# A change to a kernel

A Trainium2 kernel in Tile. Each change is traced through the code before it is run; then its result is given, and at the end why.

## The kernel

This version passes the check below. Lines that stand in the diff are not repeated here, as marked.

~~~python
from contextlib import ExitStack
import concourse.bass as bass
import concourse.tile as tile
from concourse import mybir
from concourse.bass import ts
from concourse.masks import make_identity
from concourse._compat import with_exitstack
F32 = mybir.dt.float32
BF16 = mybir.dt.bfloat16
U8 = mybir.dt.uint8
AF = mybir.ActivationFunctionType
ALU = mybir.AluOpType
AX = mybir.AxisListType
PSUM = bass.MemoryType.PSUM
P = 128
FMAX = 3.4028234663852886e38
MAGIC = 12582912.0
LN_EPS = 1e-5
RMS_EPS = 1e-8
QUANT_EPS = 1e-5
@with_exitstack
def kernel_body(
    ctx: ExitStack,
    tc: tile.TileContext,
    x: bass.AP,
    latent_ctx: bass.AP,
    mask: bass.AP,
    ln_x_g: bass.AP,
    ln_x_b: bass.AP,
    ln_l_g: bass.AP,
    ln_l_b: bass.AP,
    q_gamma: bass.AP,
    k_gamma: bass.AP,
    w_q: bass.AP,
    w_kv: bass.AP,
    w_out: bass.AP,
    b_out: bass.AP,
    w1: bass.AP,
    conv_w: bass.AP,
    conv_b: bass.AP,
    w2: bass.AP,
    out: bass.AP,
):
    nc = tc.nc
    _, NL, D = x.shape
    NX = latent_ctx.shape[1]
    DH = q_gamma.shape[0]
    H = D // DH
    NPAIR = H * DH // P
# ... lines 50 to 79 stand in the diff
    w2T = const.tile([P, NH, D], BF16, name="w2T")
# ... lines 81 to 112 stand in the diff
            groups.append((False, a, n // P, P) if n >= P else (False, a, 1, n))
        order = [0] + list(range(NL // 512, len(groups))) + list(range(1, NL // 512))
        groups = [groups[i] for i in order]
        toks = {}
        def load(i):
            latent, t0, nb, rows = groups[i]
            t = pw.tile([P, 4, D], F32, tag="tok", name="tok", bufs=3)
            if latent:
                nc.sync.dma_start(t, x_t[:, t0 // P : t0 // P + 4, :])
            else:
                nc.sync.dma_start(
                    t[:rows, :nb, :],
                    latent_ctx[0, t0 : t0 + nb * rows, :].rearrange("(b p) d -> p b d", p=rows),
                )
            toks[i] = t
        load(0)
        load(1)
        def column(name, src):
            t = pro.tile([P, ND], F32, name=name)
            nc.scalar.dma_start(t, src.rearrange("(c p) -> p c", p=P))
            return t
        def head_column(name, src):
            t = pro.tile([P, 1], F32, name=name)
            for i in range(P // DH):
                nc.scalar.dma_start(t[i * DH : (i + 1) * DH, :], src.rearrange("(d o) -> d o", o=1))
            return t
        lg, lb = column("lg", ln_l_g), column("lb", ln_l_b)
        wkv_sb = pro.tile([P, ND, 2 * D], F32, name="wkv_sb")
        nc.scalar.dma_start(wkv_sb, w_kv.rearrange("(c p) o -> p c o", p=P))
        wq_sb = pro.tile([P, ND, D], F32, name="wq_sb")
# ... lines 143 to 151 stand in the diff
        if NX % P:
# ... lines 153 to 165 stand in the diff
            st = pw.tile([P, 4, 6], F32, tag="st", name="st")
            mv = pw.tile([P, 4, 2], F32, tag="mv", name="mv")
            rs = pw.tile([P, 4], F32, tag="rs", name="rs")
# ... lines 169 to 183 stand in the diff
        feats = {}
        def to_features(i):
            latent, _, nb, rows = groups[i]
            g, b_ = (lg, lb) if latent else (xg, xb)
# ... lines 188 to 239 stand in the diff
                        kv[:rows, b, :], feat[:, c, c0 + b * rows : c0 + (b + 1) * rows],
# ... lines 241 to 300 stand in the diff
        for i in range(n):
# ... lines 302 to 407 stand in the diff
                for c in range(ND):
# ... lines 409 to 466 stand in the diff
            for a in range(NH):
                nc.tensor.transpose(tp[:, ts(a, P)], wi[:, a, ts(c, P)], ident16)
            nc.scalar.copy(w1T[:, c, :], tp)
        def transpose_w2(box, hf):
            wi = box["wi"].rearrange("p (a d) -> p a d", a=ND)
            tp = bank("tw2", [P, NH // 2, D], BF16)
            for i in range(NH // 2):
                for a in range(ND):
                    nc.tensor.transpose(
# ... lines 476 to 521 stand in the diff
        box = {}
        def hidden(c):
            ph = ps_h.tile([P, 2, 512], F32, tag="ph", name="ph")
            for j in range(2):
                for k in range(ND):
                    nc.tensor.matmul(
                        ph[:, j, : G + 2], w1T[:, k, ts(c + j, P)], xq_all[:, k, t0 : t0 + G + 2],
                        start=(k == 0), stop=(k == ND - 1),
                    )
            h = fp.tile([P, 2, G + 2], F32, tag="h", name="h", bufs=3)
            nc.vector.tensor_tensor(
                h, ph[:, :, : G + 2],
                ib_all[:, t0 : t0 + G + 2].unsqueeze(1).to_broadcast([P, 2, G + 2]), ALU.mult,
            )
            side = fp.tile([P, 2, G], F32, tag="side", name="side", bufs=3)
            for j in range(2):
                nc.scalar.activation(
                    t[:, c + j, :], h[:, j, 1 : G + 1], AF.Identity,
                    bias=cb_sb[:, c + j : c + j + 1], scale=cw_sb[:, c + j, 1:2],
                )
                nc.scalar.activation(
                    side[:, j, :], h[:, j, 0:G], AF.Copy, scale=cw_sb[:, c + j, 0:1]
                )
                nc.vector.scalar_tensor_tensor(
                    t[:, c + j, :], h[:, j, 2 : G + 2], cw_sb[:, c + j, 2:3], t[:, c + j, :],
                    ALU.mult, ALU.add,
                )
            nc.gpsimd.tensor_tensor(side, side, t[:, c : c + 2, :], ALU.add)
            nc.scalar.activation(t[:, c : c + 2, :], side, AF.Silu)
        def absmax():
            ac = fp.tile([P, G], F32, tag="ac", name="ac")
            nc.vector.tensor_reduce(
                ac, t.rearrange("p c t -> p t c"), AX.X, ALU.max, apply_absolute_value=True
            )
            tp = ps_f.tile([P, QPG, P], F32, tag="small", name="tpa")
            for i in range(QPG):
# ... lines 558 to 564 stand in the diff
            nc.scalar.copy(box["sb"], tb.rearrange("p i t -> p (i t)"))
        def rounding(c):
            half = t[:, ts(c, NH // 2), :]
            eng = nc.gpsimd if c == 0 else nc.vector
            eng.tensor_tensor(
                half, half, box["sb"].unsqueeze(1).to_broadcast([P, NH // 2, G]), ALU.mult
            )
            if "hq" not in box:
                box["hq"] = fp.tile([P, NH, G], BF16, tag="hq", name="hq")
            nc.vector.tensor_scalar(
                box["hq"][:, ts(c, NH // 2), :], half, MAGIC, -MAGIC, ALU.add, ALU.add
            )
        def product(i):
            qb = g * QPG + i
            py = ps_f.tile([P, D], F32, tag="py", name="py")
            for c in range(NH):
                nc.tensor.matmul(
                    py, box["hq"][:, c, ts(i, P)], w2T[:, c, :], start=(c == 0), stop=(c == NH - 1)
# ... lines 583 to 589 stand in the diff
        return first, [absmax, lambda: (rounding(1), rounding(0)), lambda: (product(0), product(1))]
    rest = []
    for g in range(NG):
        first, new = feed_forward(g)
        first[0]()
        for k, step in enumerate(first[1:]):
            if rest:
                rest.pop(0)()
            step()
        rest = new
    for step in rest:
        step()
_INS = [
    'x', 'ctx_1024', 'mask_BxS2_bk0',
    'L0_xattn_ln_x_g', 'L0_xattn_ln_x_b', 'L0_xattn_ln_l_g', 'L0_xattn_ln_l_b',
    'L0_xattn_q_gamma', 'L0_xattn_k_gamma', 'L0_xattn_W_q', 'L0_xattn_W_kv', 'L0_xattn_W_out',
    'L0_xattn_b_out', 'L0_ffn_w1', 'L0_ffn_conv_w', 'L0_ffn_conv_b', 'L0_ffn_w2',
]
_OUTS = [((1, 2048, 256), 'float32')]
def kernel(**inputs):
    import numpy as _np
    import concourse.bacc as _bacc
    import concourse.tile as _tile
    from concourse import mybir as _mybir
    from concourse.bass_utils import run_bass_kernel_spmd as _run
    nc = _bacc.Bacc("TRN2", target_bir_lowering=False, num_devices=1)
    arrays, args = {}, []
    for name in _INS:
        a = _np.ascontiguousarray(inputs[name])
        arrays[f"in_{name}_dram"] = a
        args.append(nc.dram_tensor(f"in_{name}_dram", a.shape, _mybir.dt.from_np(a.dtype), kind="ExternalInput").ap())
    for i, (shape, dtype) in enumerate(_OUTS):
        dt = _mybir.dt.from_np(_np.dtype(dtype))
        args.append(nc.dram_tensor(f"out_{i}_dram", shape, dt, kind="ExternalOutput").ap())
    with _tile.TileContext(nc) as tc:
        kernel_body(tc, *args)
    r = _run(nc, [arrays], core_ids=[0])
    got = tuple(r.results[0][f"out_{i}_dram"] for i in range(len(_OUTS)))
    return got[0]
~~~

## The check

Each version is built for the chip and then run in the instruction-level simulator with its race detector on. The run must end, and the outputs must be finite and agree with the reference within bounds. A version can fail by a data race, a semaphore race, a deadlock, NaN or inf, wrong values, a read of memory that it has not written, or a refusal by the build. The simulator fills memory that was never written with NaN and refuses most reads of bytes that still belong to an earlier tile. Tile gives a tile its slot at its first write; tiles of one tag take their slots in the order in which the code first writes them, while other ready work may be reordered; a deadlock over slots is found when the kernel is built.

## Change 1, to the kernel above

~~~diff
--- before.py
+++ after.py
@@ -50,30 +50,39 @@
     ND = D // P
     HID = w1.shape[0]
     NH = HID // P
-    NK = NX + NL
     NQB = NL // P
     G = 256
     QPG = G // P
     NG = NL // G
+    QW = 512
+    NU = NL // QW
+    NSUB = QW // P
+    assert QW == 512 and NSUB * D == NPAIR * QW
     assert D == 256 and NPAIR == 2 and NL % 512 == 0
     x_t = x.rearrange("o (n p) d -> p (o n) d", p=P)
     out_t = out.rearrange("o (n p) d -> p (o n) d", p=P)
-    xblocks = [(i * P, min(P, NX - i * P)) for i in range((NX + P - 1) // P)]
-    kblocks = xblocks + [(NX + i * P, P) for i in range(NL // P)]
+    NCB = (NX + P - 1) // P
+    NLB = NL // P
+    NKB = NCB + NLB
+    NK = NKB * P
     const = ctx.enter_context(tc.tile_pool(name="const", bufs=1))
+    sm = ctx.enter_context(tc.tile_pool(name="sm", bufs=4))
     ident = const.tile([P, P], F32, name="ident")
     make_identity(nc, ident)
     ident16 = const.tile([P, P], BF16, name="ident16")
     nc.vector.tensor_copy(ident16, ident)
     ones = const.tile([P, P], F32, name="ones")
     nc.gpsimd.memset(ones, 1.0)
-    neg_half = const.tile([P, 4], F32, name="neg_half")
-    nc.gpsimd.memset(neg_half, -0.5)
-    pos_half = const.tile([P, 2 * H], F32, name="pos_half")
-    nc.gpsimd.memset(pos_half, 0.5)
-    maskc = const.tile([P, len(xblocks)], F32, name="maskc")
     ones16 = const.tile([P, P], BF16, name="ones16")
     nc.vector.memset(ones16, 1.0)
+    neg_half = const.tile([P, 2 * H], F32, name="neg_half")
+    nc.gpsimd.memset(neg_half, -0.5)
+    def inverse_root(x, floor, op, rows, shape):
+        nc.gpsimd.tensor_scalar(x, x, floor, None, op)
+        e = neg_half[:rows, : shape[-1]] if len(shape) == 1 else neg_half[
+            :rows, : shape[0] * shape[1]
+        ].rearrange("p (a b) -> p a b", a=shape[0])
+        nc.gpsimd.tensor_tensor(x, x, e, ALU.pow)
     wo_sb = const.tile([P, ND, D], F32, name="wo_sb")
     bo_sb = const.tile([P, D], F32, name="bo_sb")
     w1T = const.tile([P, ND, HID], BF16, name="w1T")
@@ -81,32 +90,64 @@
     cw_sb = const.tile([P, NH, 3], F32, name="cw_sb")
     cb_sb = const.tile([P, NH], F32, name="cb_sb")
     w_mean = const.tile([P, 2], F32, name="w_mean")
+    maskc = const.tile([P, NCB], F32, name="maskc")
     xq_all = const.tile([P, ND, NL + 2], BF16, name="xq_all")
-    ib_all = const.tile([P, NL + 2], F32, name="ib_all")
-    x1_all = const.tile([P, NQB, D], F32, name="x1_all")
+    units1 = const.tile([P, NQB], F32, name="units1")
     for edge in (0, NL + 1):
         nc.gpsimd.memset(xq_all[:, :, edge : edge + 1], 0.0)
-        nc.gpsimd.memset(ib_all[:, edge : edge + 1], 0.0)
-    def rsqrt_eps(dst, var, n, rows=P):
-        nc.gpsimd.tensor_scalar(dst, var, LN_EPS, None, ALU.add)
-        nc.gpsimd.tensor_tensor(dst, dst, neg_half[:rows, :n], ALU.pow)
-    sm = ctx.enter_context(tc.tile_pool(name="sm", bufs=4))
+    q_un = [const.tile([P, NPAIR * QW], F32, name=f"q_un{g}") for g in range(NU)]
+    qT = [t.rearrange("p (j q) -> p j q", j=NPAIR) for t in q_un]
+    x1 = [q_un[qb // NSUB].rearrange("p (s d) -> p s d", d=D)[:, qb % NSUB, :] for qb in range(NQB)]
+    NC = QW // 32
+    sel = const.tile([P, NC], F32, name="sel")
+    nc.vector.tensor_copy(sel, ident[:, 0:NC])
+    for base in (32, 80, 112):
+        nc.vector.tensor_tensor(sel, sel, ident[:, base : base + NC], ALU.add)
+    second = const.tile([P, 1], F32, name="second")
+    nc.vector.memset(second, 0.0)
+    for base in (32, 96):
+        nc.vector.memset(second[base : base + 32, :], -1.0)
     att = ExitStack()
     keys = att.enter_context(tc.tile_pool(name="keys", bufs=1))
     kT = keys.tile([P, NPAIR, NK], F32, name="kT")
-    qT = keys.tile([P, NPAIR, NL], F32, name="qT")
-    v_sb = keys.tile([P, len(kblocks), D], F32, name="v_sb")
-    maskb = keys.tile([P, NX], F32, name="maskb")
-    wts = att.enter_context(tc.tile_pool(name="wts", bufs=1))
-    w1_sb = wts.tile([P, NH, D], F32, name="w1_sb")
-    w2_sb = wts.tile([P, ND, HID], F32, name="w2_sb")
-    with tc.tile_pool(name="pro", bufs=1) as pro, tc.tile_pool(
-        name="pw", bufs=2
-    ) as pw, tc.tile_pool(name="ps_kv", bufs=2, space=PSUM) as ps_kv, tc.tile_pool(
-        name="ps_p", bufs=4, space=PSUM
-    ) as ps_p:
-        def bank(name, shape, dtype=F32):
-            return ps_p.tile(shape, dtype, tag="bank", name=name)
+    v_sb = keys.tile([P, NKB, D], F32, name="v_sb")
+    if NX % P:
+        nc.gpsimd.memset(kT[:, :, NX : NCB * P], 0.0)
+        nc.gpsimd.memset(v_sb[:, NCB - 1, :], 0.0)
+    ring = att.enter_context(tc.tile_pool(name="ring", bufs=NCB + 1))
+    mxp = att.enter_context(tc.tile_pool(name="mxp", bufs=2))
+    ps_b = att.enter_context(tc.tile_pool(name="ps_b", bufs=3, space=PSUM))
+    ps_o = att.enter_context(tc.tile_pool(name="ps_o", bufs=1, space=PSUM))
+    ps_1 = att.enter_context(tc.tile_pool(name="ps_1", bufs=1, space=PSUM))
+    def big(name):
+        return ps_b.tile([P, 2, 512], F32, tag="big", name=name)
+    def bank(name, shape, dtype=F32):
+        return ps_1.tile(shape, dtype, tag="bank", name=name)
+    def halves(hh):
+        return slice(hh * DH, (hh + 1) * DH)
+    units = [(g, pr) for g in range(NU) for pr in range(NPAIR)]
+    mxs, staged = {}, {}
+    def raw_scores(u, j, st, start=True):
+        g, pr = units[u]
+        for hh in range(2):
+            nc.tensor.matmul(
+                st[:, hh, :], kT[halves(hh), pr, ts(j, P)], qT[g][halves(hh), pr, :],
+                start=start, stop=True,
+            )
+    def look_ahead(u, j):
+        if u not in mxs:
+            mxs[u] = mxp.tile([P, 2, NC, NKB], F32, tag="mxs", name="mxs")
+        st = big("sa")
+        raw_scores(u, j, st)
+        if j < NCB:
+            sg = ring.tile([P, 2, QW], F32, tag="sg", name="sg")
+            nc.scalar.activation(sg, st, AF.Identity, bias=maskc[:, j : j + 1])
+            staged[u, j] = st = sg
+        nc.vector.tensor_reduce(
+            mxs[u][:, :, :, j], st.rearrange("p h (c i) -> p h c i", i=32), AX.X, ALU.max,
+            apply_transpose=True,
+        )
+    with tc.tile_pool(name="pro", bufs=1) as pro, tc.tile_pool(name="pw", bufs=2) as pw:
         groups = [(True, a, 4, P) for a in range(0, NL, 512)]
         for a in range(0, NX, 512):
             n = min(512, NX - a)
@@ -143,9 +184,7 @@
         nc.scalar.dma_start(wq_sb, w_q.rearrange("(c p) o -> p c o", p=P))
         kg, qg = head_column("kg", k_gamma), head_column("qg", q_gamma)
         xg, xb = column("xg", ln_x_g), column("xb", ln_x_b)
-        mask8 = pro.tile([P, NX], U8, name="mask8")
-        nc.scalar.dma_start(mask8, mask.to_broadcast([P, NX]))
-        mask8c = pro.tile([P, len(xblocks)], U8, name="mask8c")
+        mask8c = pro.tile([P, NCB], U8, name="mask8c")
         nc.gpsimd.memset(mask8c, 0)
         full = NX // P
         nc.scalar.dma_start(mask8c[:, :full], mask[0, : full * P].rearrange("(j p) -> p j", p=P))
@@ -153,13 +192,10 @@
             nc.scalar.dma_start(
                 mask8c[: NX % P, full : full + 1], mask[0, full * P :].rearrange("(p o) -> p o", o=1)
             )
-        nc.sync.dma_start(w1_sb, w1.rearrange("(a p) d -> p a d", p=P))
-        nc.sync.dma_start(w2_sb, w2.rearrange("(a p) d -> p a d", p=P))
         nc.sync.dma_start(wo_sb, w_out.rearrange("(c p) o -> p c o", p=P))
         nc.sync.dma_start(bo_sb, b_out.rearrange("(o d) -> o d", o=1).to_broadcast([P, D]))
         nc.sync.dma_start(cw_sb, conv_w.rearrange("(c p) o k -> p c (o k)", p=P))
         nc.sync.dma_start(cb_sb, conv_b.rearrange("(c p) -> p c", p=P))
-        nc.vector.tensor_scalar(qg, qg, DH ** -0.5, None, ALU.mult)
         def normalize(i):
             latent, _, nb, rows = groups[i]
             t = toks[i]
@@ -169,15 +205,15 @@
             for b in range(nb):
                 nc.vector.bn_stats(st[:rows, b, :], t[:rows, b, :])
                 nc.vector.bn_aggr(mv[:rows, b, :], st[:rows, b, :])
-            rsqrt_eps(rs[:rows, :nb], mv[:rows, :nb, 1], nb, rows)
+            r, v = rs[:rows, :nb], mv[:rows, :nb, 1]
             if latent:
-                r2 = pw.tile([P, 4], F32, tag="r2", name="r2")
-                nc.gpsimd.tensor_tensor(r2, rs, rs, ALU.mult)
-                nc.gpsimd.tensor_tensor(r2, r2, mv[:, :, 1], ALU.mult)
-                rsqrt_eps(r2, r2, 4)
-                nc.gpsimd.tensor_tensor(rs, rs, r2, ALU.mult)
+                nc.vector.tensor_scalar(r, v, 1.0 + LN_EPS, None, ALU.mult)
+                inverse_root(r, LN_EPS * LN_EPS, ALU.add, rows, (nb,))
+            else:
+                nc.vector.tensor_copy(r, v)
+                inverse_root(r, LN_EPS, ALU.add, rows, (nb,))
             for b in range(nb):
-                nc.gpsimd.tensor_scalar(
+                nc.vector.tensor_scalar(
                     t[:rows, b, :], t[:rows, b, :], mv[:rows, b, 0:1], rs[:rows, b : b + 1],
                     ALU.subtract, ALU.mult,
                 )
@@ -188,52 +224,50 @@
             n = nb * rows
             t = toks.pop(i)
             feats[i] = pw.tile([P, ND, 512], F32, tag="feat", name="feat")
+            tp = big("tp")
             for c in range(ND):
-                tp = bank("tp", [P, 512])
                 for b in range(nb):
                     nc.tensor.transpose(
-                        tp[:, b * rows : (b + 1) * rows], t[:rows, b, ts(c, P)], ident[:rows, :rows]
+                        tp[:, c, b * rows : (b + 1) * rows], t[:rows, b, ts(c, P)],
+                        ident[:rows, :rows],
                     )
                 nc.scalar.activation(
-                    feats[i][:, c, :n], tp[:, :n], AF.Identity,
+                    feats[i][:, c, :n], tp[:, c, :n], AF.Identity,
                     bias=b_[:, c : c + 1], scale=g[:, c : c + 1],
                 )
-        def inverse_rms(src, nb, rows):
+        later = []
+        def head_norm(src, nb, rows, gamma, dst, then):
+            raw = pw.tile([P, 2, D], F32, tag="raw", name="raw", bufs=4)
             sq = pw.tile([P, 2, D], F32, tag="sq", name="sq")
-            ss = pw.tile([P, 2, H], F32, tag="ss", name="ss", bufs=3)
+            ss = pw.tile([P, 2, H], F32, tag="ss", name="ss", bufs=4)
             nc.scalar.activation(sq[:rows, :nb, :], src, AF.Square, scale=DH ** -0.5)
+            nc.scalar.copy(raw[:rows, :nb, :], src)
             nc.vector.tensor_reduce(
                 ss[:rows, :nb, :], sq[:rows, :nb, :].rearrange("p b (h d) -> p b h d", d=DH),
                 AX.X, ALU.add,
             )
-            s = ss[:rows, :nb, :].rearrange("p b h -> p (b h)")
-            nc.gpsimd.tensor_tensor(s, s, pos_half[:rows, : nb * H], ALU.pow)
-            nc.vector.tensor_scalar(s, s, RMS_EPS, None, ALU.max)
-            nc.vector.reciprocal(s, s)
-            return ss
-        later = []
-        def head_norm(src, nb, rows, gamma, dst, col, done=None):
-            ss = inverse_rms(src, nb, rows)
+            s = ss[:rows, :nb, :]
+            inverse_root(s, RMS_EPS * RMS_EPS, ALU.max, rows, (nb, H))
             def finish():
-                nn = pw.tile([P, 2, H, DH], F32, tag="nn", name="nn")
+                nn = pw.tile([P, 2, D], F32, tag="nn", name="nn")
                 nc.vector.tensor_tensor(
-                    nn[:rows, :nb], src.rearrange("p b (h d) -> p b h d", d=DH),
-                    ss[:rows, :nb, :].unsqueeze(3).to_broadcast([rows, nb, H, DH]), ALU.mult,
-                )
-                tp = bank("tph", [P, NPAIR, 2 * P])
+                    nn[:rows, :nb, :].rearrange("p b (h d) -> p b h d", d=DH),
+                    raw[:rows, :nb, :].rearrange("p b (h d) -> p b h d", d=DH),
+                    s.unsqueeze(3).to_broadcast([rows, nb, H, DH]), ALU.mult,
+                )
+                tp = ps_o.tile([P, NPAIR, 2 * P], F32, tag="ot", name="tph")
                 for b in range(nb):
-                    nf = nn[:rows, b].rearrange("p h d -> p (h d)")
                     for j in range(NPAIR):
                         nc.tensor.transpose(
-                            tp[:, j, b * rows : (b + 1) * rows], nf[:, ts(j, P)], ident[:rows, :rows]
+                            tp[:, j, b * rows : (b + 1) * rows], nn[:rows, b, ts(j, P)],
+                            ident[:rows, :rows],
                         )
-                n = nb * rows
-                nc.scalar.activation(
-                    dst[:, :, col : col + n], tp[:, :, :n], AF.Copy, scale=gamma
-                )
+                nc.scalar.activation(dst, tp[:, :, : nb * rows], AF.Copy, scale=gamma)
+                then()
             later.append(finish)
+        ready = []
         def project_kv(j, nb, rows, feat, c0):
-            kv = ps_kv.tile([P, 2, 2 * D], F32, tag="kv", name="kv")
+            kv = big("kv")
             for b in range(nb):
                 for c in range(ND):
                     nc.tensor.matmul(
@@ -241,60 +275,65 @@
                         wkv_sb[:, c, :], start=(c == 0), stop=(c == ND - 1),
                     )
             nc.scalar.copy(v_sb[:rows, j : j + nb, :], kv[:rows, :nb, D:])
-            head_norm(kv[:rows, :nb, :D], nb, rows, kg, kT, kblocks[j][0])
+            head_norm(
+                kv[:rows, :nb, :D], nb, rows, kg, kT[:, :, j * P : j * P + nb * rows],
+                lambda: ready.extend(range(j, j + nb)),
+            )
         def project_q(qb, feat, c0):
-            qp = ps_kv.tile([P, 2, 2 * D], F32, tag="kv", name="qp")
+            qp = bank("qp", [P, 2, D])
             for b in range(2):
                 for c in range(ND):
                     nc.tensor.matmul(
-                        qp[:, b, :D], feat[:, c, c0 + b * P : c0 + (b + 1) * P], wq_sb[:, c, :],
+                        qp[:, b, :], feat[:, c, c0 + b * P : c0 + (b + 1) * P], wq_sb[:, c, :],
                         start=(c == 0), stop=(c == ND - 1),
                     )
-            head_norm(qp[:, :, :D], 2, P, qg, qT, qb * P)
+            g, s = divmod(qb, NSUB)
+            head_norm(qp, 2, P, qg, qT[g][:, :, s * P : (s + 2) * P], lambda: None)
         def parts(i):
             latent, t0, nb, rows = groups[i]
             feat = feats.pop(i)
+            if latent:
+                for b in range(0, nb, 2):
+                    yield lambda b=b: project_q(t0 // P + b, feat, b * P)
             for b in range(0, nb, 2):
                 n = min(2, nb - b)
-                j = t0 // P + b + (len(xblocks) if latent else 0)
+                j = t0 // P + b + (NCB if latent else 0)
                 yield lambda j=j, n=n, b=b: project_kv(j, n, rows, feat, b * P)
-                if latent:
-                    yield lambda b=b: project_q(t0 // P + b, feat, b * P)
         normalize(0)
+        nc.vector.tensor_scalar(qg, qg, DH ** -0.5, None, ALU.mult)
         to_features(0)
         normalize(1)
-        nc.vector.tensor_scalar(maskb, mask8, FMAX, -FMAX, ALU.mult, ALU.add)
         nc.vector.tensor_scalar(maskc, mask8c, FMAX, -FMAX, ALU.mult, ALU.add)
         for i in range(len(groups)):
             if i + 2 < len(groups):
                 load(i + 2)
             for n, part in enumerate(parts(i)):
                 part()
-                if len(later) > 1:
-                    later.pop(0)()
                 if n == 0 and i + 1 < len(groups):
                     to_features(i + 1)
                     if i + 2 < len(groups):
                         normalize(i + 2)
-        while later:
-            later.pop(0)()
-    QW = 512
-    NU = NL // QW
-    NSUB = QW // P
+                if len(later) > 2:
+                    later.pop(0)()
+                for _ in range(min(2, len(ready))):
+                    look_ahead(0, ready.pop(0))
+        while later or ready:
+            if later:
+                later.pop(0)()
+            if ready:
+                look_ahead(0, ready.pop(0))
     tasks = []
     def run_tasks(n):
         for _ in range(min(n, len(tasks))):
             tasks.pop(0)()
-    def quant_scales(amax, i, n):
+    def quant_scales(amax, n):
         nc.vector.tensor_scalar(amax, amax, QUANT_EPS, None, ALU.max)
         sc = sm.tile([P, QPG], F32, tag="qsc", name="qsc")
         nc.vector.reciprocal(sc[:, :n], amax)
         nc.vector.tensor_scalar(sc[:, :n], sc[:, :n], 127.0, None, ALU.mult)
-        unit = sm.tile([P, QPG], F32, tag="unit", name="unit", bufs=6)
-        nc.vector.tensor_scalar(
-            unit[:, :n], amax, w_mean[:, i : i + 1], 1.0 / 127.0, ALU.mult, ALU.mult
-        )
-        return sc, unit
+        return sc
+    def product_units(amax, i):
+        nc.vector.tensor_scalar(amax, amax, w_mean[:, i : i + 1], 1.0 / 127.0, ALU.mult, ALU.mult)
     def broadcast_rows(tp, cols):
         n = cols.shape[1]
         cm = sm.tile([P, QPG, P], F32, tag="cm", name="cm", bufs=2)
@@ -302,106 +341,83 @@
             nc.gpsimd.tensor_scalar(cm[:, i, :], ones, cols[:, i : i + 1], None, ALU.mult)
             nc.tensor.transpose(tp[:, i, :], cm[:, i, :], ident)
     with att:
-        wk = att.enter_context(tc.tile_pool(name="wk", bufs=2))
+        wk = att.enter_context(tc.tile_pool(name="wk", bufs=1))
         ptp = att.enter_context(tc.tile_pool(name="ptp", bufs=4))
         acp = att.enter_context(tc.tile_pool(name="acp", bufs=2))
-        ps_t = att.enter_context(tc.tile_pool(name="ps_t", bufs=2, space=PSUM))
-        ps_o = att.enter_context(tc.tile_pool(name="ps_o", bufs=1, space=PSUM))
-        ps_1 = att.enter_context(tc.tile_pool(name="ps_1", bufs=3, space=PSUM))
-        def bank(name, shape, dtype=F32):
-            return ps_1.tile(shape, dtype, tag="bank", name=name)
-        spans = [(a, min(512, NX - a), True) for a in range(0, NX, 512)]
-        spans += [(NX + a, 512, False) for a in range(0, NL, 512)]
-        units = [(g, pr) for g in range(NU) for pr in range(NPAIR)]
-        def halves(hh):
-            return slice(hh * DH, (hh + 1) * DH)
-        packs = [keys.tile([P, NSUB, 2, DH], BF16, name=f"pack{i}") for i in range(2)]
-        for pk in packs:
-            nc.vector.memset(pk, 0.0)
-        def max_steps(u):
-            g, pr = units[u]
-            pk = packs[u % 2]
-            for sub in range(NSUB):
-                qb = g * NSUB + sub
-                mx = sm.tile([P, 2, len(spans)], F32, tag="mx", name="mx")
-                for i, (k0, n, masked) in enumerate(spans):
-                    scs = [bank(f"sc{hh}", [P, 512]) for hh in range(2)]
-                    for hh in range(2):
-                        nc.tensor.matmul(
-                            scs[hh][:, :n], qT[halves(hh), pr, ts(qb, P)],
-                            kT[halves(hh), pr, k0 : k0 + n], start=True, stop=True,
-                        )
-                    for hh in range(2):
-                        if masked:
-                            junk = wk.tile([P, 512], F32, tag="junk", name="junk")
-                            nc.vector.tensor_tensor_reduce(
-                                out=junk[:, :n], in0=scs[hh][:, :n], in1=maskb[:, k0 : k0 + n],
-                                scale=1.0, scalar=-FMAX, op0=ALU.add, op1=ALU.max,
-                                accum_out=mx[:, hh, i : i + 1],
-                            )
-                        else:
-                            nc.vector.tensor_reduce(
-                                mx[:, hh, i : i + 1], scs[hh][:, :n], AX.X, ALU.max
-                            )
-                    if i == len(spans) - 1:
-                        nm = sm.tile([P, 2], F32, tag="nm", name="nm")
-                        nc.vector.tensor_reduce(nm, mx, AX.X, ALU.max, negate=True)
-                        nc.vector.tensor_copy(pk[:, sub, :, 0], nm)
-                        nc.vector.tensor_tensor(
-                            pk[:, sub, :, 1], nm, pk[:, sub, :, 0], ALU.subtract
-                        )
-                    yield
-        def max_rows(u):
-            pk = packs[u % 2]
-            tp = bank("tpm", [P, NSUB, P], BF16)
-            for sub in range(NSUB):
-                nc.tensor.transpose(
-                    tp[:, sub, :], pk[:, sub, :, :].rearrange("p a b -> p (a b)"), ident16
-                )
-            mrow = wk.tile([P, QW], BF16, tag="mrow", name="mrow")
-            nc.scalar.copy(mrow, tp.rearrange("p a b -> p (a b)"))
-            return mrow
-        def scores_t(u, j, mrow):
-            g, pr = units[u]
-            k0, rows = kblocks[j]
-            st = ps_t.tile([P, 2, QW], F32, tag="st", name="st")
+        shifts = {}
+        def column_maxima(u):
+            m1 = sm.tile([P, 2 * NC], F32, tag="m1", name="m1", bufs=2)
+            nc.vector.tensor_reduce(
+                m1, mxs.pop(u).rearrange("p h c j -> p (h c) j"), AX.X, ALU.max
+            )
+            m4 = sm.tile([P, 4, 2 * NC], F32, tag="m4", name="m4", bufs=2)
+            nc.vector.tensor_copy(m4, m1.unsqueeze(1).to_broadcast([P, 4, 2 * NC]))
+            return m4
+        def row_maxima(m4):
+            tp = bank("tpm", [P, P])
+            nc.tensor.transpose(tp, m4.rearrange("p a b -> p (a b)"), ident)
+            nm = sm.tile([P, 32], F32, tag="nm", name="nm", bufs=2)
+            nc.vector.tensor_reduce(
+                nm, tp.rearrange("p (a i) -> p i a", a=4), AX.X, ALU.max, negate=True
+            )
+            hi = sm.tile([P, 32], BF16, tag="hi", name="hi", bufs=2)
+            nc.vector.tensor_copy(hi, nm)
+            val = sm.tile([P, 32], F32, tag="val", name="val", bufs=2)
+            nc.vector.scalar_tensor_tensor(val, hi, second, nm, ALU.mult, ALU.add)
+            rows = wk.tile([P, NC, 32], BF16, tag="rows", name="rows", bufs=2)
+            nc.vector.tensor_tensor(
+                rows, val.unsqueeze(1).to_broadcast([P, NC, 32]),
+                sel.unsqueeze(2).to_broadcast([P, NC, 32]), ALU.mult,
+            )
+            return rows.rearrange("p c i -> p (c i)")
+        def shift(st, rows, stop):
             for hh in range(2):
                 nc.tensor.matmul(
-                    st[:rows, hh, :], ones16[halves(hh), :rows], mrow[halves(hh), :],
-                    start=True, stop=False,
-                )
-            for hh in range(2):
-                nc.tensor.matmul(
-                    st[:rows, hh, :], kT[halves(hh), pr, k0 : k0 + rows],
-                    qT[halves(hh), pr, ts(g, QW)], start=False, stop=True,
-                )
+                    st[:, hh, :], ones16[halves(hh), :], rows[halves(hh), :], start=True, stop=stop
+                )
+        def spread_shift(u, rows):
+            st = big("sh")
+            shift(st, rows, True)
+            nb = wk.tile([P, 2, QW], F32, tag="nb", name="nb")
+            nc.scalar.copy(nb, st)
+            shifts[u] = (rows, nb)
+        def probabilities(u, j):
+            rows, nb = shifts[u]
             pt = ptp.tile([P, 2, QW], F32, tag="pt", name="pt")
-            if j < len(xblocks):
-                nc.scalar.activation(pt[:rows], st[:rows], AF.Exp, bias=maskc[:rows, j : j + 1])
+            if (u, j) in staged:
+                st = staged.pop((u, j))
+                nc.vector.tensor_tensor(st, st, nb, ALU.add)
             else:
-                nc.scalar.activation(pt[:rows], st[:rows], AF.Exp)
+                st = big("st")
+                shift(st, rows, False)
+                raw_scores(u, j, st, start=False)
+            nc.scalar.activation(pt, st, AF.Exp)
             return pt
-        def attend(u, j, pt, ot, acc):
+        def attend(u, j, pt, ot, acc, first, last):
             g, pr = units[u]
-            rows = kblocks[j][1]
-            if j == 0:
+            if first:
                 nc.gpsimd.tensor_copy(acc, pt)
             else:
-                nc.gpsimd.tensor_tensor(acc[:rows], acc[:rows], pt[:rows], ALU.add)
+                nc.gpsimd.tensor_tensor(acc, acc, pt, ALU.add)
             for hh in range(2):
                 h = 2 * pr + hh
                 nc.tensor.matmul(
-                    ot[halves(hh), :], v_sb[:rows, j, h * DH : (h + 1) * DH], pt[:rows, hh, :],
-                    start=(j == 0), stop=(j == len(kblocks) - 1),
-                )
-        def normalize_rows(ot, acc, dst):
-            dn = bank("dn", [P, QW])
-            for hh in range(2):
-                nc.tensor.matmul(dn[halves(hh), :], ones[:, :DH], acc[:, hh, :], start=True, stop=True)
-            rd = wk.tile([P, QW], F32, tag="rd", name="rd")
-            nc.vector.reciprocal(rd, dn)
-            nc.vector.tensor_tensor(dst, ot, rd, ALU.mult)
-        def finish_block(qb, oT, sub, xres):
+                    ot[halves(hh), :], v_sb[:, j, h * DH : (h + 1) * DH], pt[:, hh, :],
+                    start=first, stop=last,
+                )
+        def finish_unit(ot, acc, dst):
+            nc.scalar.copy(dst, ot)
+            def divide():
+                dn = bank("dn", [P, QW])
+                for hh in range(2):
+                    nc.tensor.matmul(
+                        dn[halves(hh), :], ones[:, :DH], acc[:, hh, :], start=True, stop=True
+                    )
+                rd = wk.tile([P, QW], F32, tag="rd", name="rd")
+                nc.vector.reciprocal(rd, dn)
+                nc.vector.tensor_tensor(dst, dst, rd, ALU.mult)
+            tasks.append(divide)
+        def finish_block(qb, oT, sub):
             box = {}
             def project_out():
                 po = bank("po", [P, D])
@@ -409,58 +425,59 @@
                     nc.tensor.matmul(
                         po, oT[:, c, ts(sub, P)], wo_sb[:, c, :], start=(c == 0), stop=(c == ND - 1)
                     )
-                x1 = x1_all[:, qb, :]
-                nc.vector.tensor_tensor(x1, po, xres, ALU.add)
+                nc.vector.tensor_tensor(x1[qb], po, x1[qb], ALU.add)
                 st = sm.tile([P, 6], F32, tag="st3", name="st3")
                 mv = sm.tile([P, 2], F32, tag="mv3", name="mv3")
-                rs = sm.tile([P, 1], F32, tag="rs3", name="rs3")
-                nc.vector.bn_stats(st, x1)
+                nc.vector.bn_stats(st, x1[qb])
                 nc.vector.bn_aggr(mv, st)
-                rsqrt_eps(rs, mv[:, 1:2], 1)
-                box["mv"], box["rs"] = mv, rs
+                inverse_root(mv[:, 1:2], LN_EPS, ALU.add, P, (1,))
+                box["mv"], box["rs"] = mv, mv[:, 1:2]
             def quantize():
                 y = wk.tile([P, D], F32, tag="y", name="y")
                 nc.vector.tensor_scalar(
-                    y, x1_all[:, qb, :], box["mv"][:, 0:1], box["rs"], ALU.subtract, ALU.mult
-                )
-                am = sm.tile([P, 1], F32, tag="am1", name="am1")
+                    y, x1[qb], box["mv"][:, 0:1], box["rs"], ALU.subtract, ALU.mult
+                )
+                am = units1[:, qb : qb + 1]
                 nc.vector.tensor_reduce(am, y, AX.X, ALU.max, apply_absolute_value=True)
-                sc, unit = quant_scales(am, 0, 1)
+                sc = quant_scales(am, 1)
                 nc.vector.tensor_scalar(y, y, sc[:, 0:1], MAGIC, ALU.mult, ALU.add)
                 yq = wk.tile([P, D], BF16, tag="yq", name="yq")
                 nc.vector.tensor_scalar(yq, y, -MAGIC, None, ALU.add)
-                box["yq"], box["unit"] = yq, unit
+                box["yq"] = yq
             def spread():
                 t0 = 1 + qb * P
                 tp = bank("tpq", [P, ND, P], BF16)
                 for c in range(ND):
                     nc.tensor.transpose(tp[:, c, :], box["yq"][:, ts(c, P)], ident16)
                 nc.scalar.copy(xq_all[:, :, t0 : t0 + P], tp)
-                tb = bank("tpb", [P, 1, P])
-                broadcast_rows(tb, box["unit"][:, 0:1])
-                nc.scalar.copy(ib_all[:, t0 : t0 + P], tb[:, 0, :])
             tasks.extend([project_out, quantize, spread])
-        def quantize_weight(w_sb, i):
-            flat = w_sb.rearrange("p a d -> p (a d)")
-            half = flat.shape[1] // 2
-            box = {}
+        def quantize_weight(src, i):
+            w_sb, box = [], {}
+            def load():
+                for k in range(2):
+                    t = ring.tile([P, 2 * QW], F32, tag="sg", name="w_sb")
+                    nc.sync.dma_start(t.rearrange("p (a d) -> p a d", d=src.shape[2]), src[:, k])
+                    w_sb.append(t)
             def mean():
-                part = sm.tile([P, 1], F32, tag="part", name="part")
-                nc.vector.tensor_reduce(part, flat, AX.X, ALU.add, apply_absolute_value=True)
+                part = sm.tile([P, 2], F32, tag="part", name="part")
+                for k in range(2):
+                    nc.vector.tensor_reduce(
+                        part[:, k : k + 1], w_sb[k], AX.X, ALU.add, apply_absolute_value=True
+                    )
+                nc.vector.tensor_tensor(part[:, 0:1], part[:, 0:1], part[:, 1:2], ALU.add)
                 tot = bank("tot", [P, 1])
-                nc.tensor.matmul(tot, ones, part, start=True, stop=True)
+                nc.tensor.matmul(tot, ones, part[:, 0:1], start=True, stop=True)
                 wm = w_mean[:, i : i + 1]
                 nc.vector.tensor_scalar(wm, tot, 1.0 / (D * HID), QUANT_EPS, ALU.mult, ALU.max)
                 box["wr"] = sm.tile([P, 1], F32, tag="wr", name="wr")
                 nc.vector.reciprocal(box["wr"], wm)
-                box["wi"] = wts.tile([P, flat.shape[1]], BF16, tag="wi", name="wi")
+                box["wi"] = ring.tile([P, 4 * QW], BF16, tag="sg", name="wi")
             def part(k):
-                f = flat[:, ts(k, half)]
+                f = w_sb[k]
                 nc.vector.tensor_scalar(f, f, box["wr"], MAGIC, ALU.mult, ALU.add)
                 nc.vector.tensor_scalar(f, f, MAGIC + 1.0, MAGIC - 1.0, ALU.min, ALU.max)
-                nc.vector.tensor_scalar(box["wi"][:, ts(k, half)], f, -MAGIC, None, ALU.add)
-            tasks.extend([mean, lambda: part(0), lambda: part(1)])
-            return box
+                nc.vector.tensor_scalar(box["wi"][:, ts(k, 2 * QW)], f, -MAGIC, None, ALU.add)
+            return box, [load], [mean, lambda: part(0), lambda: part(1)]
         def transpose_w1(box, c):
             wi = box["wi"].rearrange("p (a d) -> p a d", a=NH)
             tp = bank("tw1", [P, HID], BF16)
@@ -476,46 +493,71 @@
                         tp[:, i, ts(a, P)], wi[:, a, ts(hf * (NH // 2) + i, P)], ident16
                     )
             nc.scalar.copy(w2T[:, ts(hf, NH // 2), :], tp)
-        box1 = quantize_weight(w1_sb, 0)
-        tasks.extend([lambda c=c: transpose_w1(box1, c) for c in range(ND)])
-        box2 = quantize_weight(w2_sb, 1)
-        tasks.extend([lambda c=c: transpose_w2(box2, c) for c in range(2)])
-        for _ in max_steps(0):
-            pass
-        mrow = max_rows(0)
-        oT = None
-        xres = []
-        for u, (g, pr) in enumerate(units):
-            ahead = max_steps(u + 1) if u + 1 < len(units) else iter(())
-            if pr == 0:
-                oT = wk.tile([P, NPAIR, QW], F32, tag="oT", name="oT")
-                xres = []
-                for sub in range(NSUB):
-                    xr = wk.tile([P, D], F32, tag="xres", name="xres", bufs=2 * NSUB)
-                    nc.sync.dma_start(xr, x_t[:, g * NSUB + sub, :])
-                    nc.gpsimd.tensor_tensor(xr, xr, bo_sb, ALU.add)
-                    xres.append(xr)
-            ot = ps_o.tile([P, QW], F32, tag="ot", name="ot")
-            acc = acp.tile([P, 2, QW], F32, tag="acc", name="acc")
-            pts = {0: scores_t(u, 0, mrow)}
-            for j in range(len(kblocks)):
-                if j + 1 < len(kblocks):
-                    pts[j + 1] = scores_t(u, j + 1, mrow)
-                next(ahead, None)
-                attend(u, j, pts.pop(j), ot, acc)
-                run_tasks(1)
-            for _ in ahead:
-                pass
+        def weight_tasks():
+            box1, load1, rest1 = quantize_weight(w1.rearrange("(k a p) d -> p k a d", p=P, k=2), 0)
+            box2, load2, rest2 = quantize_weight(w2.rearrange("(k a p) d -> p k a d", p=P, k=2), 1)
+            tasks.extend(load1 + load2 + rest1)
+            tasks.extend([lambda c=c: transpose_w1(box1, c) for c in range(ND)])
+            tasks.extend(rest2)
+            tasks.extend([lambda c=c: transpose_w2(box2, c) for c in range(2)])
+        order = []
+        for i in range(max(NCB, NLB)):
+            order += [i] * (i < NCB) + [NCB + i] * (i < NLB)
+        AHEAD = 2
+        EARLY = 3
+        steps = [(u, i) for u in range(len(units)) for i in range(NKB)]
+        spread_shift(0, row_maxima(column_maxima(0)))
+        pts = {}
+        def prepare(k):
+            if k < len(steps):
+                u, i = steps[k]
+                pts[k] = probabilities(u, order[i])
+        for k in range(AHEAD):
+            prepare(k)
+        oT = m4 = ot = acc = None
+        for k, (u, i) in enumerate(steps):
+            g, pr = units[u]
+            if i == 0:
+                if pr == 0:
+                    oT = wk.tile([P, NPAIR, QW], F32, tag="oT", name="oT")
+                ot = ps_o.tile([P, QW], F32, tag="ot", name="ot")
+                acc = acp.tile([P, 2, QW], F32, tag="acc", name="acc")
+                if u == len(units) - 1:
+                    weight_tasks()
             if u + 1 < len(units):
-                mrow = max_rows(u + 1)
-            normalize_rows(ot, acc, oT[:, pr, :])
-            if pr == NPAIR - 1:
-                for sub in range(NSUB):
-                    finish_block(g * NSUB + sub, oT, sub, xres[sub])
+                lo, hi = (min(NKB, n * NKB // (NKB - EARLY)) for n in (i, i + 1))
+                for n in range(lo, hi):
+                    look_ahead(u + 1, order[n])
+                if i == NKB - EARLY:
+                    m4 = column_maxima(u + 1)
+            prepare(k + AHEAD) if i + AHEAD < NKB else None
+            attend(u, order[i], pts.pop(k), ot, acc, i == 0, i == NKB - 1)
+            if u + 1 < len(units) and i == NKB - EARLY:
+                spread_shift(u + 1, row_maxima(m4))
+            if i + AHEAD >= NKB:
+                prepare(k + AHEAD)
+            run_tasks(1)
+            if i == NKB - 1:
+                finish_unit(ot, acc, oT[:, pr, :])
+                if pr == NPAIR - 1:
+                    nc.sync.dma_start(
+                        q_un[g].rearrange("p (s d) -> p s d", d=D), x_t[:, ts(g, NSUB), :]
+                    )
+                    for sub in range(NSUB):
+                        nc.gpsimd.tensor_tensor(x1[g * NSUB + sub], x1[g * NSUB + sub], bo_sb, ALU.add)
+                        finish_block(g * NSUB + sub, oT, sub)
         run_tasks(len(tasks))
     fp = ctx.enter_context(tc.tile_pool(name="fp", bufs=2))
     ps_h = ctx.enter_context(tc.tile_pool(name="ps_h", bufs=2, space=PSUM))
     ps_f = ctx.enter_context(tc.tile_pool(name="ps_f", bufs=2, space=PSUM))
+    ib_all = fp.tile([P, NL + 2], F32, name="ib_all", bufs=1)
+    for edge in (0, NL + 1):
+        nc.gpsimd.memset(ib_all[:, edge : edge + 1], 0.0)
+    product_units(units1, 0)
+    for qb in range(0, NQB, QPG):
+        tb = ps_f.tile([P, QPG, P], F32, tag="small", name="tpb")
+        broadcast_rows(tb, units1[:, qb : qb + QPG])
+        nc.scalar.copy(ib_all[:, 1 + qb * P : 1 + (qb + QPG) * P], tb.rearrange("p i t -> p (i t)"))
     def feed_forward(g):
         t0 = g * G
         t = fp.tile([P, NH, G], F32, tag="t", name="t", bufs=3)
@@ -558,7 +600,9 @@
                 nc.tensor.transpose(tp[:, i, :], ac[:, ts(i, P)], ident)
             am = sm.tile([P, QPG], F32, tag="am2", name="am2")
             nc.vector.tensor_reduce(am, tp, AX.X, ALU.max)
-            sc, box["unit"] = quant_scales(am, 1, QPG)
+            sc = quant_scales(am, QPG)
+            product_units(am, 1)
+            box["unit"] = am
             tb = ps_f.tile([P, QPG, P], F32, tag="small", name="tpb")
             broadcast_rows(tb, sc)
             box["sb"] = fp.tile([P, G], F32, tag="sb", name="sb")
@@ -583,7 +627,7 @@
                 )
             res = fp.tile([P, D], F32, tag="res", name="res", bufs=3)
             nc.vector.scalar_tensor_tensor(
-                res, py, box["unit"][:, i : i + 1], x1_all[:, qb, :], ALU.mult, ALU.add
+                res, py, box["unit"][:, i : i + 1], x1[qb], ALU.mult, ALU.add
             )
             nc.sync.dma_start(out_t[:, qb, :], res)
         first = [lambda c=c: hidden(c) for c in range(0, NH, 2)]
~~~

### Trace

1. Hunks in order.
 - Setup: `xblocks`/`kblocks` become `NCB`, `NLB`, `NKB`. `sm` moves up, and `inverse_root`, `q_un`/`qT`/`x1` views, `sel` and `second` are added. `ib_all`, `x1_all` and `maskb` go.
 - Pools: `ring` (NCB+1, tag "sg"), `mxp`, `ps_b` (3), `ps_o` (1) and `ps_1` (1); `look_ahead` is added.
 - Prologue: one-step latent rsqrt, PSUM features in "big", `raw` copies, q projected before kv, and `later`/`ready` queues.
 - Attention: maxima from transposed scores, `rows`, `nb`, staged context scores, `finish_unit`, x reloaded into `q_un`, weights through `ring`.
 - Feed-forward: `ib_all` is built from `units1`; `am` becomes the unit.

2. Sizes. D=256, NPAIR=2, DH=64, H=4, NL=2048. A `w_sb` tile of 1024 elements must equal (NH/2)·256, so NH=8 and HID=1024; w2 gives 1·1024, which agrees. NX is not printed; if it is 1024, as the name `ctx_1024` suggests, NCB=8, NKB=24. PSUM in attention: 3·2+1+1 = 8 banks. Feed-forward: `ps_h` 2·2 and `ps_f` two tags·2 = 8.

3. SBUF. const is about 38 KiB, kT and v_sb 24 KiB each, ring 36, mxp 6: about 128 KiB. The prologue adds about 44 KiB, and later wk+ptp+acp add about 38. If NX is 1024, this is far from 208 KiB.

4. Is the latent root equal? Before: rs=(v+e)^-.5, times (v/(v+e)+e)^-.5. The product is (v+ev+e²)^-.5. The new lines give `1.0 + LN_EPS` times v plus `LN_EPS * LN_EPS`, the same. Head norm: max(ms, 1e-16)^-.5 equals 1/max(rms, 1e-8). `neg_half` is 8 wide, and nb·H is at most 8.

5. Does `look_ahead(0, j)` read q before it is written? Group 0 queues q(0), q(2), k(0), k(2) in `later`, popped FIFO. `ready.extend` runs only inside the k `finish`, so all four column blocks of `qT[0]` are written first. `maskc` is written before the loop. `raw` has 4 slots, and `later` never exceeds 3.

6. Padding. `kT[:, :, NX : NCB * P]` and `v_sb[:, NCB - 1, :]` are zeroed ahead of the partial writes, and `mask8c` is zero there, so the bias is -FMAX. The staged value plus `nb` stays near -FMAX, exp gives 0, and v is 0. No NaN arises.

7. Maxima. The reduce with `apply_transpose=True` is used as: partition (quadrant q, i), column c holds the max over quadrant q's 32 keys for query 32c+i. `m1` maxes over j, and `m4` repeats it four times to 128 columns. After the transpose, row (rep, h, c) has columns (q, i); `"p (a i) -> p i a"` maxes over q. So `nm[(rep,h,c), i]` is minus the maximum. The Trainium skill gives VectorE a 32×32 block transpose but does not say how it combines with a reduce; the printed use is coherent with that granularity.

8. Selection. Half 0 (partitions 0–63) must pick h=0: partitions 0–15 and 32–47. Half 1 must pick h=1: 80–95 and 112–127. `sel` sums ident at 0, 32, 80 and 112, an exact match. `second` is -1 on 32–63 and 96–127, so those reps carry nm-hi and the others bf16(nm)=hi. The `ones16` matmul over each half sums hi+lo. Any common shift cancels in the ratio, and both staged and fresh scores receive the same rows.

9. PSUM groups. `shift(st, rows, False)` opens with start in bank hh, then `raw_scores(..., start=False)` adds into the same bank. Each bank belongs to one row half, so no two row tiles share a bank. `ot` and `dn` halves lie in different quadrants.

10. Could `ring` (9 slots) deadlock? At u, i=0: steps 0 and 1 are prepared, CB0 is consumed, 7 staged remain, plus one new makes 8. At i=6: n=6,7; new 4, and prepared through 7 leaves 4: total 8. At i=13: new 8, consumed 8. New minus consumed never exceeds 1, which 9 slots hold.

11. Weights in the last unit. Step 0 runs `divide`, step 1 load1, step 2 load2. At step 2, CB0–2 are consumed, leaving 5+4 = 9. At step 4 `wi` makes 4+4+1 = 9, with CB3 consumed by `prepare` before `run_tasks`. The second `wi` comes at step 9, after w1's tiles are released. No cycle. This would need checking again only if NX were far smaller.

12. `nb` has one slot. `spread_shift(u+1)` is at i=21, after `prepare(k + AHEAD)` made step 23, the last of unit u. At i=22 the next unit is prepared with `shifts[u+1]` set. look_ahead at i=20 reaches hi=21·24//21=24, so `column_maxima` at i=21 reads a full `mxs`. `pts` holds at most 3 of 4 slots.

13. Does the x reload overwrite live q? The DMA into `q_un[g]` is issued at i=23, pr=1. Every `raw_scores` on `qT[g]` precedes it in code, and look_ahead then uses `qT[g+1]`. The views share one tile, so the write-after-read is tracked. The bias add and `project_out` come after it.

14. `oT` has one slot. Its 13 tasks run in the first 13 steps of the next unit, before that unit's copy at step 23. `ot` is copied before the next unit's first matmul. `acc` has two slots, and `divide` runs at step 0.

15. Units. `units1` columns are clamped by `quant_scales`, and `product_units(units1, 0)` runs after `run_tasks(len(tasks))`, when `w_mean[:, 0:1]` exists. `ib_all` columns 1..2048 come from eight pairs, with the edges memset. In `absmax`, `sc` is taken before `am` is scaled, and `am2` has 4 slots. GpSimd touches only SBUF in every new call.

16. Forecast. No fault was found. The riskiest new access is the transposed max reduce read from PSUM. Its layout is closed by the `"p (a i) -> p i a"` reduce and `sel`, while its acceptance by the build rests on no printed line. The next riskiest is `q_un` reuse, closed by the reload standing after the last `raw_scores`. A pass is the likely result.

Verdict before the run: it passes the check (chance of passing: 82 in 100).

### Result

The version passed the check. It also gave the right result on a Trainium2 chip.

## Why change 1 passed

A near version read memory that it had not written, or went out of bounds:

~~~text
RuntimeError: Attempt to read data for sbuf tensor w_mean_80 (id: 17) accessed memory that's uninitialized
~~~

From that version to this one:

~~~diff
--- before.py
+++ after.py
@@ -327,11 +327,12 @@
         for _ in range(min(n, len(tasks))):
             tasks.pop(0)()
-    def quant_scales(amax, i, n, unit):
+    def quant_scales(amax, n):
         nc.vector.tensor_scalar(amax, amax, QUANT_EPS, None, ALU.max)
         sc = sm.tile([P, QPG], F32, tag="qsc", name="qsc")
         nc.vector.reciprocal(sc[:, :n], amax)
         nc.vector.tensor_scalar(sc[:, :n], sc[:, :n], 127.0, None, ALU.mult)
-        nc.vector.tensor_scalar(unit, amax, w_mean[:, i : i + 1], 1.0 / 127.0, ALU.mult, ALU.mult)
         return sc
+    def product_units(amax, i):
+        nc.vector.tensor_scalar(amax, amax, w_mean[:, i : i + 1], 1.0 / 127.0, ALU.mult, ALU.mult)
     def broadcast_rows(tp, cols):
         n = cols.shape[1]
@@ -437,7 +438,7 @@
                     y, x1[qb], box["mv"][:, 0:1], box["rs"], ALU.subtract, ALU.mult
                 )
-                am = sm.tile([P, 1], F32, tag="am1", name="am1")
+                am = units1[:, qb : qb + 1]
                 nc.vector.tensor_reduce(am, y, AX.X, ALU.max, apply_absolute_value=True)
-                sc = quant_scales(am, 0, 1, units1[:, qb : qb + 1])
+                sc = quant_scales(am, 1)
                 nc.vector.tensor_scalar(y, y, sc[:, 0:1], MAGIC, ALU.mult, ALU.add)
                 yq = wk.tile([P, D], BF16, tag="yq", name="yq")
@@ -553,4 +554,5 @@
     for edge in (0, NL + 1):
         nc.gpsimd.memset(ib_all[:, edge : edge + 1], 0.0)
+    product_units(units1, 0)
     for qb in range(0, NQB, QPG):
         tb = ps_f.tile([P, QPG, P], F32, tag="small", name="tpb")
@@ -599,6 +601,7 @@
             am = sm.tile([P, QPG], F32, tag="am2", name="am2")
             nc.vector.tensor_reduce(am, tp, AX.X, ALU.max)
-            box["unit"] = sm.tile([P, QPG], F32, tag="unit", name="unit")
-            sc = quant_scales(am, 1, QPG, box["unit"])
+            sc = quant_scales(am, QPG)
+            product_units(am, 1)
+            box["unit"] = am
             tb = ps_f.tile([P, QPG, P], F32, tag="small", name="tpb")
             broadcast_rows(tb, sc)
~~~

The easiest place to break was the moved weight work. `weight_tasks()` now runs only when `u == len(units) - 1`, so `mean`, the writer of `w_mean[:, i : i + 1]`, is traced in the eighth of eight units. Token blocks are quantized much earlier: the tasks of blocks 0 to 3 are queued when unit 1 ends. `divide`, `project_out` and `quantize` then take steps 0, 1 and 2 of unit 2.

In the near version, `quant_scales` multiplied by `w_mean[:, i : i + 1]` inside `quantize`, so that read came before any write. The message names exactly `w_mean_80` as uninitialized.

Here `quantize` keeps only the clamped maximum in `units1`. `product_units(units1, 0)` applies the mean after `run_tasks(len(tasks))`. The values to quantize need only `sc`, which does not use `w_mean`. `am` is likewise scaled in `absmax` only after `sc` is taken, when both means exist.

The old kernel multiplied early as well. It was protected by `box1 = quantize_weight(w1_sb, 0)`, queued before the first attention unit and so before any `finish_block`. The deciding rule, that memory must be written before it is read, comes from the stated check and the message.

The trace in hindsight. The forecast was right. The deciding step is 15: `product_units(units1, 0)` stands after `run_tasks(len(tasks))`, "when `w_mean[:, 0:1]` exists". It did not spell out that a multiply in `quantize` would come too early, and step 16 ranked other accesses as riskier. Step 2 guessed NX from the name `ctx_1024`, and the ring and space counts in steps 3, 10, 11 and 12 rest on that. Step 7 left the transposed max reduce open; the build, simulator and chip results settle that it is accepted and that the outputs are right with it here.

To carry over. When a producer such as the weight mean is moved later in a queue of deferred tasks, find the first task that reads its output and check that it is traced after the write. Values that need only the local maximum may stay early, while the factor that needs the mean must move behind it.
